# A change to a kernel

A Trainium2 kernel in Tile for eight cores. Each change is traced through the code before it is run; then its result is given, and at the end why.

## The reference

~~~python
import numpy as np
import jax
import jax.numpy as jnp
def _softmax(x, axis=-1):
    return jax.nn.softmax(x, axis=axis)
def _gelu(x):
    return jax.nn.gelu(x, approximate=True)
def _silu(x):
    return jax.nn.silu(x)
def _sigmoid(x):
    return jax.nn.sigmoid(x)
def _layernorm(x, axis=-1, eps=1e-05):
    m = jnp.mean(x, axis=axis, keepdims=True)
    v = jnp.var(x, axis=axis, keepdims=True)
    return (x - m) / jnp.sqrt(v + eps)
def _scatter_add(tgt, idx, src, axis=0):
    return tgt.at[idx].add(src)
def _segment_sum(src, seg, n):
    return jax.ops.segment_sum(src, seg, n)
kernel_name = 'mk_cond_resid_d2_seqx_r8_57bb48'
def setup_float32(seed: int=0):
    np.random.seed(seed)
    _w = jnp.asarray
    def _rec_inputs():
        import jax
        import jax.numpy as jnp
        _rk = jax.random.key(0)
        x = -0.0002071 + 1 * jax.random.normal(jax.random.fold_in(_rk, 1), (128, 32, 128), jnp.float32)
        _lenS = 32 - jax.random.randint(jax.random.fold_in(_rk, 7), (128,), 0, max(1, 32 // 4) + 1, jnp.int32)
        _lenS2 = 32 - jax.random.randint(jax.random.fold_in(_rk, 8), (128,), 0, max(1, 32 // 4) + 1, jnp.int32)
        cond_8 = jax.random.uniform(jax.random.fold_in(_rk, 11), (128, 8), jnp.float32, 0.0, 0.983423)
        return (x, cond_8)
    x, cond_8 = _rec_inputs()
    def _L0_cond_setup():
        import jax, jax.numpy as jnp
        import numpy as np
        R = 16
        ALPHA = 32.0
        SCALING = ALPHA / R
        key = jax.random.key(0)
        ks = jax.random.split(key, 6)
        B, T, C, O, E = (16, 1500, 128, 128, 8)
        x = jax.random.normal(ks[0], (B, T, C), dtype=jnp.float32)
        w = jax.random.uniform(ks[1], (B, E), dtype=jnp.float32)
        W_base = jax.random.normal(ks[2], (O, C), dtype=jnp.float32) * 0.02
        b_base = jax.random.normal(ks[3], (O,), dtype=jnp.float32) * 0.02
        As = jax.random.normal(ks[4], (E, R, C), dtype=jnp.float32) * 0.02
        Bs = jax.random.normal(ks[5], (E, O, R), dtype=jnp.float32) * 0.02
        return {'x': x, 'w': w, 'W_base': W_base, 'b_base': b_base, 'As': As, 'Bs': Bs}
    _L0_cond_all = _L0_cond_setup()
    _L0_cond_in = {k: v for k, v in _L0_cond_all.items() if k in ('W_base', 'b_base', 'As', 'Bs')}
    del _L0_cond_all
    def _L1_cond_setup():
        import jax, jax.numpy as jnp
        import numpy as np
        TOP_K = 2
        NUM_MOE_LAYERS = 12
        def _gemma_mlp(x, gate_w, up_w, down_w):
            g = jnp.einsum('bsh,hi->bsi', x, gate_w)
            u = jnp.einsum('bsh,hi->bsi', x, up_w)
            return jnp.einsum('bsi,ih->bsh', jax.nn.gelu(g, approximate=True) * u, down_w)
        key = jax.random.key(0)
        ks = jax.random.split(key, 8)
        B, S, H, I, E = (32, 32, 128, 512, 8)
        std = 0.02
        return {'x': jax.random.normal(ks[0], (B, S, H), jnp.float32), 'router_logits': jax.random.normal(ks[1], (B, E), jnp.float32), 'skill_gate': jax.random.normal(ks[2], (E, H, I), jnp.float32) * std, 'skill_up': jax.random.normal(ks[3], (E, H, I), jnp.float32) * std, 'skill_down': jax.random.normal(ks[4], (E, I, H), jnp.float32) * std, 'shared_gate': jax.random.normal(ks[5], (H, I), jnp.float32) * std, 'shared_up': jax.random.normal(ks[6], (H, I), jnp.float32) * std, 'shared_down': jax.random.normal(ks[7], (I, H), jnp.float32) * std}
    _L1_cond_all = _L1_cond_setup()
    _L1_cond_in = {k: v for k, v in _L1_cond_all.items() if k in ('skill_gate', 'skill_up', 'skill_down', 'shared_gate', 'shared_up', 'shared_down')}
    del _L1_cond_all
    return {'x': x, 'cond_8': cond_8, 'L0_cond_W_base': _L0_cond_in['W_base'], 'L0_cond_b_base': _L0_cond_in['b_base'], 'L0_cond_As': _L0_cond_in['As'], 'L0_cond_Bs': _L0_cond_in['Bs'], 'L1_cond_skill_gate': _L1_cond_in['skill_gate'], 'L1_cond_skill_up': _L1_cond_in['skill_up'], 'L1_cond_skill_down': _L1_cond_in['skill_down'], 'L1_cond_shared_gate': _L1_cond_in['shared_gate'], 'L1_cond_shared_up': _L1_cond_in['shared_up'], 'L1_cond_shared_down': _L1_cond_in['shared_down']}
def reference_float32(x, cond_8, L0_cond_W_base, L0_cond_b_base, L0_cond_As, L0_cond_Bs, L1_cond_skill_gate, L1_cond_skill_up, L1_cond_skill_down, L1_cond_shared_gate, L1_cond_shared_up, L1_cond_shared_down):
    import jax
    import jax.numpy as jnp
    def _L0_cond_ref(x, w, W_base, b_base, As, Bs):
        import jax, jax.numpy as jnp
        import numpy as np
        R = 16
        ALPHA = 32.0
        SCALING = ALPHA / R
        out = jnp.einsum('btc,oc->bto', x, W_base) + b_base
        h = jnp.einsum('btc,erc->bter', x, As)
        lora = jnp.einsum('bter,eor,be->bto', h, Bs, w)
        return out + lora * SCALING
    def _L1_cond_ref(x, router_logits, skill_gate, skill_up, skill_down, shared_gate, shared_up, shared_down):
        import jax, jax.numpy as jnp
        import numpy as np
        TOP_K = 2
        NUM_MOE_LAYERS = 12
        def _gemma_mlp(x, gate_w, up_w, down_w):
            g = jnp.einsum('bsh,hi->bsi', x, gate_w)
            u = jnp.einsum('bsh,hi->bsi', x, up_w)
            return jnp.einsum('bsi,ih->bsh', jax.nn.gelu(g, approximate=True) * u, down_w)
        B = x.shape[0]
        E = skill_gate.shape[0]
        rw = jax.nn.softmax(router_logits.astype(jnp.float32), axis=-1)
        w, sel = jax.lax.top_k(rw, TOP_K)
        w = w / w.sum(axis=-1, keepdims=True)
        w = w.astype(x.dtype)
        scale = 1.0 / NUM_MOE_LAYERS
        w = scale * w + (1.0 - scale) * jax.lax.stop_gradient(w)
        dense_w = jnp.zeros((B, E), x.dtype).at[jnp.arange(B)[:, None], sel].add(w)
        def step(acc, params):
            g, u, d, we = params
            return (acc + we[:, None, None] * _gemma_mlp(x, g, u, d), None)
        out, _ = jax.lax.scan(step, jnp.zeros_like(x), (skill_gate, skill_up, skill_down, dense_w.T))
        out = out + _gemma_mlp(x, shared_gate, shared_up, shared_down)
        return out
    x = x + _L0_cond_ref(x, cond_8, L0_cond_W_base, L0_cond_b_base, L0_cond_As, L0_cond_Bs)
    x = x + _L1_cond_ref(x, cond_8, L1_cond_skill_gate, L1_cond_skill_up, L1_cond_skill_down, L1_cond_shared_gate, L1_cond_shared_up, L1_cond_shared_down)
    return x
_drawn_inputs = setup_float32
def setup_float32(seed=0):
    import zlib
    import numpy as np
    out = dict(_drawn_inputs(seed))
    spreads = {}
    factors = {'L0_cond_b_base': 2.833,
     'L1_cond_skill_gate': 6.463,
     'L1_cond_skill_up': 6.396,
     'L1_cond_skill_down': 6.392,
     'L1_cond_shared_gate': 4.607,
     'L1_cond_shared_up': 4.525,
     'L1_cond_shared_down': 4.523}
    for name, (base, spread) in spreads.items():
        noise = np.random.default_rng([zlib.crc32(name.encode()), seed]).standard_normal(out[name].shape)
        drawn = base * np.exp(spread * noise) if base else spread * noise
        out[name] = jnp.asarray(drawn.astype(out[name].dtype))
    for name, factor in factors.items():
        out[name] = (out[name] * factor).astype(out[name].dtype)
    return out
def setup_inputs():
    return {k: jnp.asarray(v).astype(jnp.bfloat16) for k, v in setup_float32(0).items()}
def reference(**inputs):
    out = reference_float32(**{k: v.astype(jnp.float32) for k, v in inputs.items()})
    return jax.tree.map(lambda v: v.astype(jnp.bfloat16), out)
~~~

## The kernel

This version passes the check below.

~~~python
from contextlib import ExitStack
import ml_dtypes
import numpy as np
import concourse.bass as bass
import concourse.tile as tile
from concourse import mybir
from concourse.dve_ops import TENSOR_TENSOR_REDUCE
from concourse.libnrt import PhysicalAddress
from concourse.masks import make_identity
from concourse.replica_groups import get_dma_mask_from_physical, logical_to_physical_core_id
BF = mybir.dt.bfloat16
F32 = mybir.dt.float32
I32 = mybir.dt.int32
U32 = mybir.dt.uint32
U16 = mybir.dt.uint16
ACT = mybir.ActivationFunctionType
ALU = mybir.AluOpType
AX = mybir.AxisListType
ET = mybir.EngineType
R8 = ("core_b", "core_a", "hbm")
SLOT = [0, 1, 4, 5, 2, 3, 6, 7]
def input_shard_spec():
    return {"x": (R8, None, None), "cond_8": (R8, None)}
def _table():
    t = np.zeros((16, 321), np.float32)
    t[:, 177:193] = np.eye(16)
    for s in range(16):
        t[s, 0:128] = 16.0 * ((np.arange(128) % 16) == s)
        t[s, 128:144] = s < np.arange(16)
        t[s, 128 + s] = -100.0
        t[s, 144] = s
        t[s, 193:321] = (np.arange(128) // 8) == s
    t[:, 145:153] = np.arange(8)
    t[:, 153:161] = 16 * np.arange(8) + 100
    t[:, 161:177] = np.arange(16) - 100
    return t.astype(ml_dtypes.bfloat16)
def kernel(tc: tile.TileContext, ins: dict, outs: list) -> None:
    nc = tc.nc
    out = outs[0]
    x, cond = ins["x"], ins["cond_8"]
    table = nc.inline_tensor(_table(), name="route_table")
    with (
        tc.sbuf_pool(name="const", bufs=1) as cp,
        tc.sbuf_pool(name="wts", bufs=1) as wp,
        tc.sbuf_pool(name="act", bufs=1) as ap,
        tc.sbuf_pool(name="work", bufs=5) as kp,
        tc.psum_pool(name="pg", bufs=3) as pg,
        tc.psum_pool(name="pu", bufs=3) as pu,
        tc.psum_pool(name="py", bufs=2) as py,
        tc.manual_schedule(),
        ExitStack() as es,
    ):
        xtok = ap.tile([128, 4, 128], BF, name="xtok")
        nc.sync.dma_start(out=xtok[:].rearrange("p j f -> p (j f)"),
                          in_=x[:, :, :].rearrange("s t f -> (s t f)").rearrange("(p f) -> p f", p=128))
        as_ = cp.tile([128, 128], BF, name="as_")
        nc.sync.dma_start(out=as_[:], in_=ins["L0_cond_As"][:, :, :].rearrange("e r c -> (e r) c"))
        cond16 = cp.tile([16, 8], BF, name="cond16")
        nc.scalar.dma_start(out=cond16[:], in_=cond[:, :])
        bs = cp.tile([128, 8, 16], BF, name="bs")
        nc.scalar.dma_start(out=bs[:], in_=ins["L0_cond_Bs"][:, :, :].rearrange("e o r -> o e r"))
        nc.scalar.preload_act_table(ACT.Gelu_apprx_tanh)
        ct = cp.tile([16, 321], BF, name="ct")
        nc.gpsimd.dma_start(out=ct[:], in_=table[:, :])
        wb = cp.tile([128, 128], BF, name="wb")
        nc.gpsimd.dma_start(out=wb[:], in_=ins["L0_cond_W_base"][:, :])
        bb = cp.tile([128, 1], BF, name="bb")
        nc.gpsimd.dma_start(out=bb[:], in_=ins["L0_cond_b_base"][:].rearrange("(p o) -> p o", o=1))
        ident = cp.tile([128, 128], BF, name="ident")
        make_identity(nc, ident[:])
        sg = wp.tile([128, 512], BF, name="sg")
        su = wp.tile([128, 512], BF, name="su")
        sd = wp.tile([128, 4, 128], BF, name="sd")
        WG = [wp.tile([128, 2, 512], BF, name=f"wg{j}") for j in range(4)]
        WU = [wp.tile([128, 2, 512], BF, name=f"wu{j}") for j in range(4)]
        WD = [wp.tile([128, 2, 4, 128], BF, name=f"wd{j}") for j in range(4)]
        def ldg(t, n, j):
            nc.sync.dma_start(out=t[j][:], in_=ins[n][2 * j:2 * j + 2].rearrange("e h i -> h e i"))
        def ldd(j):
            (nc.gpsimd if j == 3 else nc.sync).dma_start(out=WD[j][:].rearrange("p e c h -> p e (c h)"),
                              in_=ins["L1_cond_skill_down"][2 * j:2 * j + 2].rearrange("e (p c) h -> p e (c h)", c=4))
        nc.sync.dma_start(out=sg[:], in_=ins["L1_cond_shared_gate"][:, :])
        ldg(WG, "L1_cond_skill_gate", 0)
        nc.sync.dma_start(out=su[:], in_=ins["L1_cond_shared_up"][:, :])
        ldg(WU, "L1_cond_skill_up", 0)
        ldd(0)
        for j in range(1, 4):
            ldg(WG, "L1_cond_skill_gate", j)
            ldg(WU, "L1_cond_skill_up", j)
            if j < 3:
                ldd(j)
        zz = cp.tile([128, 512], BF, name="zz")
        nc.vector.memset(zz[:], 0.0)
        oneb = cp.tile([16, 128], BF, name="oneb")
        nc.vector.memset(oneb[:], 1.0)
        ci = [cp.tile([128, 2], U16, name=f"ci{b}") for b in range(4)]
        for t in ci[2:]:
            nc.vector.memset(t[:], 0)
        xbuf = ap.tile([128, 1024 + 512 + 1024], BF, name="xbuf")
        nc.gpsimd.memset(xbuf[:, 0:1024].bitcast(F32), 0.0)
        nc.gpsimd.memset(xbuf[:, 1536:2560].bitcast(F32), 0.0)
        nc.gpsimd.dma_start(out=sd[:], in_=ins["L1_cond_shared_down"][:, :].rearrange("(p c) h -> p c h", c=4))
        x1T = xbuf[:, 1024:1536]
        ypad0 = ap.tile([128, 1056], BF, name="ypad0")
        yr = [ap.tile([128, m * 32], BF, name=f"y{b}") for b, m in enumerate((65, 34, 17, 17))]
        ypad1 = ap.tile([128, 1056], BF, name="ypad1")
        nc.vector.memset(ypad0[:].bitcast(F32), 0.0)
        nc.vector.memset(yr[0][:].bitcast(F32), 0.0)
        PIECES = [(1, 1, 0), (4, 2, 0), (2, 2, 0), (6, 2, 0), (1, 1, 1), (4, 2, 1), (2, 2, 1), (6, 2, 1)]
        got = [ap.tile([128, m, 256], BF, name=f"got{s0}{h}") for s0, m, h in PIECES]
        wm = pu.tile([128, 512], F32, name="wm", tag="u")
        def warm(n, w=512):
            for i in range(n):
                nc.tensor.matmul(wm[:, 0:w], lhsT=zz[:, 0:128], rhs=zz[:, 0:w], start=True, stop=True)
        warm(5)
        regs = {}
        for en, vs in ((nc.tensor, (1,)), (nc.scalar, (1,)), (nc.vector, (1,))):
            regs[en.engine] = {v: en.to_reg(v) for v in vs}
        cf = cp.tile([16, 8], F32, name="cf")
        nc.vector.tensor_copy(cf[:], cond16[:])
        crep = cp.tile([16, 8, 16], BF, name="crep")
        nc.vector.tensor_copy(crep[:], cond16[:].unsqueeze(2).to_broadcast([16, 8, 16]))
        m8 = cp.tile([16, 8], F32, name="m8")
        nc.vector.max(out=m8[:], in_=cf[:])
        ix = cp.tile([16, 8], U32, name="ix")
        nc.vector.max_index(out=ix[:], in_max=m8[:], in_values=cf[:])
        tps = [pg.tile([128, 2, 128], BF, name=f"tp{i}", tag="g") for i in range(2)]
        tqa = pg.tile([128, 128], BF, name="tqa", tag="g")
        pr = py.tile([128, 512], F32, name="pr", tag="y")
        main = [py.tile([128, 2, 128], F32, name="main0", tag="y")]
        l0w = [cp.tile([128, 128], BF, name=f"l0w{i}") for i in range(3)]
        xTt = [ap.tile([128, 2, 128], BF, name=f"xT{i}") for i in range(2)]
        xTh = [t[:].rearrange("p j t -> p (j t)") for t in xTt]
        for j in range(2):
            nc.tensor.transpose(tps[0][:, j, :], xtok[:, j, :], ident[:])
        nc.tensor.transpose(tqa[:], as_[:], ident[:])
        for j in range(2):
            nc.tensor.transpose(tps[1][:, j, :], xtok[:, 2 + j, :], ident[:])
        nc.tensor.matmul(pr[:, 16:32], lhsT=crep[:].rearrange("s e r -> s (e r)"), rhs=ident[0:16, 0:16], start=True, stop=True)
        def l0_x(j):
            nc.tensor.matmul(main[0][:, j, :], lhsT=xtok[:, j, :], rhs=ident[:], start=(j == 0), stop=False, skip_group_check=True)
        l0_x(0)
        nc.vector.tensor_copy(xTt[0][:], tps[0][:])
        nc.scalar.copy(l0w[0][:], tqa[:])
        nc.scalar.copy(xTt[1][:], tps[1][:])
        w2 = cp.tile([128, 16], F32, name="w2")
        nc.vector.tensor_scalar_mul(w2[:], pr[:, 16:32], 2.0)
        ixr = cp.tile([16, 2], F32, name="ixr")
        nc.vector.tensor_copy(ixr[:], ix[:, 0:2])
        ixf = cp.tile([16, 2], F32, name="ixf")
        nc.vector.tensor_tensor(out=ixf[:, 0:1], in0=ixr[:, 0:1], in1=ixr[:, 1:2], op=ALU.min)
        nc.vector.tensor_tensor(out=ixf[:, 1:2], in0=ixr[:, 0:1], in1=ixr[:, 1:2], op=ALU.max)
        tqw = pu.tile([128, 128], BF, name="tqw", tag="u")
        ph = [pu.tile([128, 512], F32, name=f"ph{i}", tag="u") for i in range(2)]
        tqb = pg.tile([128, 128], BF, name="tqb", tag="g")
        main.append(pg.tile([128, 2, 128], F32, name="main1", tag="g"))
        for i in range(2):
            nc.tensor.matmul(ph[i][:, 0:256], lhsT=l0w[0][:], rhs=xTh[i], start=True, stop=True)
            if i == 0:
                nc.tensor.transpose(tqw[:], wb[:], ident[:])
                nc.scalar.copy(l0w[1][:], tqw[:])
        l0_x(1)
        nc.tensor.transpose(tqb[:], bs[:].rearrange("o e r -> o (e r)"), ident[:])
        nc.scalar.copy(l0w[2][:], tqb[:])
        hts = [ap.tile([128, 2, 16, 8], BF, name=f"hts{i}") for i in range(2)]
        def lora(i):
            nc.vector.tensor_tensor(out=hts[i][:], in0=ph[i][:, 0:256].rearrange("p (j s t) -> p j s t", j=2, t=8),
                                    in1=w2[:].unsqueeze(1).unsqueeze(3).to_broadcast([128, 2, 16, 8]), op=ALU.mult)
        lora(0)
        lt = cp.tile([16, 2], F32, name="lt")
        mk = cp.tile([16, 2, 8], BF, name="mk")
        nc.vector.tensor_tensor(out=mk[:], in0=ct[:, 145:153].unsqueeze(1).to_broadcast([16, 2, 8]),
                                in1=ixf[:].unsqueeze(2).to_broadcast([16, 2, 8]), op=ALU.is_equal)
        lora(1)
        nc.vector.tensor_tensor(out=lt[:, 0:1], in0=ixr[:, 0:1], in1=ixr[:, 1:2], op=ALU.is_lt)
        mm = cp.tile([16, 8], BF, name="mm")
        nc.gpsimd.tensor_add(mm[:], mk[:, 0, :], mk[:, 1, :])
        d01 = cp.tile([16, 2], F32, name="d01")
        nc.gpsimd.tensor_sub(d01[:, 0:1], m8[:, 0:1], m8[:, 1:2])
        nc.gpsimd.tensor_sub(d01[:, 1:2], m8[:, 1:2], m8[:, 0:1])
        nc.gpsimd.tensor_scalar(out=lt[:, 1:2], in0=lt[:, 0:1], scalar1=2.0, scalar2=-1.0, op0=ALU.mult, op1=ALU.add)
        dd = cp.tile([16, 2], F32, name="dd")
        nc.gpsimd.tensor_scalar(out=dd[:], in0=d01[:], scalar1=lt[:, 1:2], scalar2=None, op0=ALU.mult)
        for i in range(2):
            nc.tensor.matmul(main[i][:].rearrange("p j t -> p (j t)"), lhsT=l0w[1][:], rhs=xTh[i], start=(i == 1), stop=False, skip_group_check=True)
        bbf = cp.tile([128, 1], F32, name="bbf")
        nc.scalar.copy(bbf[:], bb[:])
        x1h = x1T.rearrange("p (t h j) -> p h j t", h=2, j=2)
        def l0_end(i):
            nc.tensor.matmul(main[i][:].rearrange("p j t -> p (j t)"), lhsT=l0w[2][:], rhs=hts[i][:].rearrange("p j s t -> p (j s t)"),
                             start=False, stop=True, skip_group_check=True)
        l0_end(0)
        nc.scalar.activation(out=x1h[:, 0], in_=main[0][:], func=ACT.Identity, bias=bbf[:], scale=1.0)
        th = cp.tile([16, 2], F32, name="th")
        nc.scalar.activation(out=th[:], in_=dd[:], func=ACT.Tanh, scale=0.5)
        wk = cp.tile([16, 3], BF, name="wk")
        nc.gpsimd.tensor_scalar(out=wk[:, 0:2], in0=th[:], scalar1=0.5, scalar2=0.5, op0=ALU.mult, op1=ALU.add)
        w6 = cp.tile([16, 2], F32, name="w6")
        nc.gpsimd.tensor_tensor(out=w6[:], in0=wk[:, 0:2], in1=mk[:, :, 6], op=ALU.mult)
        nc.gpsimd.tensor_add(wk[:, 2:3], w6[:, 0:1], w6[:, 1:2])
        l0_end(1)
        nc.vector.scalar_tensor_tensor(out=x1h[:, 1], in0=main[1][:], scalar=bbf[:], in1=xTt[1][:], op0=ALU.add, op1=ALU.add)
        nc.tensor.matmul(pr[0:16, 0:8], lhsT=ct[:, 128:144], rhs=mm[:], start=True, stop=True)
        nc.tensor.matmul(pr[:, 8:16], lhsT=oneb[:], rhs=mm[:], start=True, stop=True)
        oo = cp.tile([16, 8, 16], BF, name="oo")
        nc.vector.tensor_tensor(out=oo[:], in0=pr[0:16, 0:8].unsqueeze(2).to_broadcast([16, 8, 16]),
                                in1=ct[:, 161:177].unsqueeze(1).to_broadcast([16, 8, 16]), op=ALU.is_equal)
        cnt = cp.tile([1, 8], I32, name="cnt")
        nc.vector.tensor_scalar(out=cnt[:], in0=pr[0:1, 8:16], scalar1=1.0, scalar2=32.0, op0=ALU.max, op1=ALU.mult)
        sr = cp.tile([16, 8], F32, name="sr")
        nc.vector.tensor_add(sr[:], pr[0:16, 0:8], ct[:, 153:161])
        pd = cp.tile([16, 2, 8], F32, name="pd")
        nc.gpsimd.tensor_tensor(out=pd[:], in0=mk[:], in1=sr[:].unsqueeze(1).to_broadcast([16, 2, 8]), op=ALU.mult)
        s6 = cp.tile([16, 1], BF, name="s6")
        nc.gpsimd.tensor_tensor(out=s6[:], in0=mm[:, 6:7], in1=sr[:, 6:7], op=ALU.mult)
        pi = py.tile([128, 256], F32, name="pi", tag="y")
        xl = cp.tile([16, 8], BF, name="xl")
        xi = cp.tile([128, 8], U16, name="xi")
        sl = cp.tile([128, 3], I32, name="sl")
        wt = cp.tile([128, 3], F32, name="wt")
        xs = [ap.tile([128, 2, 16, 32], BF, name=f"xs{j}") for j in range(4)]
        def xgather(j):
            nc.gpsimd.indirect_copy(xs[j][:].rearrange("p e s t -> p (e s t)").bitcast(F32).rearrange("p (n t) -> p n t", t=16),
                                    x1T.bitcast(F32).rearrange("p (s t) -> p s t", t=16), xi[:, 2 * j:2 * j + 2], i_know_this_is_slow=True)
        def lists_x():
            nc.tensor.matmul(pi[:, 0:8], lhsT=ct[:, 0:128], rhs=xl[:], start=True, stop=True)
            nc.tensor.matmul(pi[:, 64:66], lhsT=ct[:, 0:128], rhs=sid[:], start=True, stop=True)
            nc.tensor.matmul(pi[:, 66:67], lhsT=ct[:, 0:128], rhs=s6[:], start=True, stop=True)
            nc.tensor.matmul(pi[:, 32:35], lhsT=ct[:, 193:321], rhs=wk[:], start=True, stop=True)
            nc.vector.tensor_copy(xi[:], pi[:, 0:8])
            nc.vector.tensor_copy(sl[:], pi[:, 64:67])
            for j in range(4):
                xgather(j)
        def lists_clamp():
            nc.gpsimd.tensor_scalar(out=ci[0][:], in0=sl[:, 0:2], scalar1=1024, scalar2=None, op0=ALU.min)
            cm = cp.tile([128, 2], I32, name="cm")
            nc.gpsimd.tensor_scalar(out=cm[:], in0=sl[:, 0:2], scalar1=-1008, scalar2=0, op0=ALU.add, op1=ALU.max)
            nc.gpsimd.tensor_scalar(out=ci[1][:], in0=cm[:], scalar1=528, scalar2=None, op0=ALU.min)
            for b, o in ((2, -1520), (3, -1776)):
                nc.gpsimd.tensor_scalar(out=ci[b][:, 0:1], in0=sl[:, 4 - b:5 - b], scalar1=o, scalar2=0, op0=ALU.add, op1=ALU.max)
        def loads(eng_type):
            _, vals = nc.values_load_multi_w_load_instructions(
                cnt[0:1, 0:8], engines=[eng_type], min_val=1, max_val=512,
                skip_runtime_bounds_check_because="counts are clamped to 1..16 where they are computed")
            return vals
        shp = {}
        def shapes(en):
            one = (regs[en.engine][1],) * 2
            vals = loads(en.engine)
            shp[en.engine] = []
            for e in range(0, 8, 4):
                sr_ = [en.shape_register(e + i) for i in range(4)]
                en.move_shape(sr_, [[(one[0], vals[e + i]), one, one, one] for i in range(4)])
                shp[en.engine].extend(sr_)
        hs = ap.tile([128, 4, 512], BF, name="hs")
        x1v = x1T.rearrange("p (t h j) -> p h j t", h=2, j=2)
        hsv = hs[:].rearrange("p c (t h j) -> p c h j t", h=2, j=2)
        base = {}
        def base_mm(c):
            if c < 0:
                base[0] = py.tile([128, 2, 2, 128], F32, name="base", tag="y")
            for h in range(2):
                for j in range(2):
                    nc.tensor.matmul(base[0][:, h, j, :], lhsT=x1v[:, h, j] if c < 0 else hsv[:, c, h, j], rhs=ident[:] if c < 0 else sd[:, c, :],
                                     start=(c < 0 and h == 0 and j == 0), stop=(c == 3), skip_group_check=True)
        units = [("s", c) for c in range(4)] + [(e, c) for e in range(8) for c in range(4)]
        n = len(units)
        G, U, GE, HH, Y = {}, {}, {}, {}, {}
        def dyn(t, e, en):
            return t.shape_from_register(shp[en.engine][e])
        x1H, hs0 = (t.rearrange("p (t h j) -> p h t j", h=2, j=2) for t in (x1T, hs[:, 0, :]))
        def th2(t):
            return t[:, 0:256].rearrange("p (t j) -> p t j", j=2)
        def mm_gu(i, P, pool, tag, W, ws):
            if i >= n:
                return
            e, c = units[max(i, 0)]
            P[i] = pool.tile([128, 512], F32, name=tag + "_e", tag=tag)
            if i < 1:
                nc.tensor.matmul(th2(P[i]), lhsT=ws[:, bass.ds(0, 128, step=4)], rhs=x1H[:, i + 1], start=True, stop=True)
            elif e == "s":
                nc.tensor.matmul(P[i][:], lhsT=ws[:, bass.ds(c, 128, step=4)], rhs=x1T, start=True, stop=True)
            else:
                nc.tensor.matmul(dyn(P[i][:], e, nc.tensor), lhsT=W[e // 2][:, e % 2, bass.ds(c, 128, step=4)],
                                 rhs=dyn(xs[e // 2][:, e % 2].rearrange("p s t -> p (s t)"), e, nc.tensor), start=True, stop=True)
        def mm_g(i):
            mm_gu(i, G, pg, "g", WG, sg)
        def mm_u(i):
            mm_gu(i, U, pu, "u", WU, su)
        def gelu(i):
            e, c = units[max(i, 0)]
            GE[i] = kp.tile([128, 512], BF, name="ge_e", tag="ge")
            o, v = GE[i][:], G[i][:]
            if i < 1:
                o, v = o[:, 0:256], v[:, 0:256]
            elif e != "s":
                o, v = dyn(o, e, nc.scalar), dyn(v, e, nc.scalar)
            nc.scalar.activation(out=o, in_=v, func=ACT.Gelu_apprx_tanh)
        def mul(i):
            e, c = units[max(i, 0)]
            if i < 1:
                nc.vector.tensor_tensor(out=hs0[:, i + 1], in0=th2(GE[i]), in1=th2(U[i]), op=ALU.mult)
                return
            if e == "s":
                nc.vector.tensor_tensor(out=hs[:, c, :], in0=GE[i][:], in1=U[i][:], op=ALU.mult)
                return
            HH[i] = kp.tile([128, 512], BF, name="hh", tag="hh")
            nc.vector.custom_op(TENSOR_TENSOR_REDUCE, out=dyn(HH[i][:], e, nc.vector), in0=dyn(U[i][:], e, nc.vector),
                                in1=dyn(GE[i][:], e, nc.vector), s0=0.0, s1=1.0)
        def mm_d(i):
            if i < 0 or units[i][0] == "s":
                return
            e, c = units[i]
            if c == 0:
                Y[e] = py.tile([128, 512], F32, name="yps", tag="y")
            nc.tensor.matmul(dyn(Y[e][:], e, nc.tensor), lhsT=WD[e // 2][:, e % 2, c, :], rhs=dyn(HH[i][:], e, nc.tensor), start=(c == 0), stop=(c == 3))
        def yev(e):
            t, o = (yr[0], 512 * e) if e < 4 else (yr[1], 32 + 512 * (e - 4)) if e < 6 else (yr[e - 4], 32)
            nc.scalar.activation(out=dyn(t[:, o:o + 512], e, nc.scalar), in_=dyn(Y[e][:], e, nc.scalar), func=ACT.Identity)
        yg = [ap.tile([128, m, 32], BF, name=f"yg{b}") for b, m in enumerate((32, 32, 17, 17))]
        def ygather(b):
            nc.gpsimd.indirect_copy(yg[b][:].rearrange("p n t -> p (n t)").bitcast(F32).rearrange("p (n t) -> p n t", t=16),
                                    yr[b][:].bitcast(F32).rearrange("p (s t) -> p s t", t=16), ci[b][:], i_know_this_is_slow=True)
        fin = {}
        def combine(b, k, h):
            v = yg[b][:, 0:32 if b < 2 else 16].rearrange("p (k s) (q h j) -> p k h j (s q)", s=16, h=2, j=2)
            if (k, h) not in fin:
                pool, tag = (pu, "u") if k == 1 or k + h == 3 else (pg, "g")
                fin[k, h] = pool.tile([128, 2, 128], F32, name=f"fin{k}{h}", tag=tag)
            for j in range(2):
                nc.tensor.matmul(fin[k, h][:, j, :], lhsT=v[:, k if b < 2 else 0, h, j], rhs=ident[:], start=(b in (0, 2) and j == 0),
                                 stop=(b == (1, 3, 2)[k]), skip_group_check=True)
        mm_g(-1)
        mm_u(-1)
        mm_g(0)
        for e in range(8):
            nc.tensor.matmul(pi[0:16, 16 + e:17 + e], lhsT=oo[:, e, :], rhs=ct[:, 144:145], start=True, stop=True)
        mm_g(1)
        mm_u(0)
        for i in (-1, 0):
            gelu(i)
        mul(-1)
        nc.vector.tensor_copy(xl[:], pi[0:16, 16:24])
        sid = cp.tile([16, 2], BF, name="sid")
        with nc.allow_low_precision(reason="slot ids are integers below 128: exact in bf16"):
            nc.vector.tensor_reduce(out=sid[:], in_=pd[:], axis=AX.X, op=ALU.add)
        mul(0)
        mm_g(2)
        lists_x()
        mm_u(1)
        mm_u(2)
        coll = es.enter_context(tc.collective(replica_groups=[list(range(8))], shared_outs=[t[:] for t in got], sems=8))
        for t in yr[1:] + [ypad1]:
            nc.gpsimd.memset(t[:].bitcast(F32), 0.0)
        lists_clamp()
        ldd(3)
        shapes(nc.tensor)
        bsb = ap.tile([128, 512], F32, name="bsb")
        for i in range(n):
            if i == 3:
                shapes(nc.vector)
            if i == 4:
                shapes(nc.scalar)
            if i:
                gelu(i)
                mul(i)
            if i == 1:
                mm_u(3)
                base_mm(0)
            mm_g(i + 3)
            if i > 1:
                mm_u(i + 2)
            mm_d(i - 1)
            if i >= 11 and i % 4 == 3:
                yev(i // 4 - 2)
            if i == 0:
                base_mm(-1)
            if i in (2, 3, 4):
                base_mm(i - 1)
            if i == 3:
                nc.scalar.copy(wt[:], pi[:, 32:35])
            if i in (7, 9):
                nc.scalar.copy(bsb[:, 128 * (i - 7):128 * (i - 5)], base[0][:, (i - 7) // 2].rearrange("p j f -> p (j f)"))
            if i in (23, 31):
                ygather(i // 31)
            if i >= n - 3:
                combine(*((0, 0, 0), (0, 1, 0), (1, 0, 0))[i - n + 3])
        mm_d(n - 1)
        ygather(2)
        yev(7)
        ygather(3)
        osb = ap.tile([128, 2, 256], BF, name="osb")
        tmp = [ap.tile([128, 256], F32, name=f"tmp{i}") for i in range(6)]
        for b, k, h in ((1, 1, 0), (0, 0, 1), (1, 0, 1), (2, 2, 0), (2, 2, 1), (0, 1, 1), (1, 1, 1), (3, 1, 0), (3, 1, 1)):
            combine(b, k, h)
        def axpy(o, k, h, prev):
            nc.vector.scalar_tensor_tensor(out=o, in0=fin[k, h][:].rearrange("p j f -> p (j f)"), scalar=wt[:, k:k + 1], in1=prev, op0=ALU.mult, op1=ALU.add)
        axpy(tmp[0][:], 0, 0, bsb[:, 0:256])
        axpy(tmp[1][:], 2, 0, tmp[0][:])
        axpy(osb[:, 0, :], 1, 0, tmp[1][:])
        for i, k in ((2, 0), (3, 2)):
            nc.scalar.activation(out=tmp[i][:], in_=fin[k, 1][:].rearrange("p j f -> p (j f)"), func=ACT.Identity, scale=wt[:, k:k + 1])
        nc.gpsimd.tensor_add(tmp[4][:], tmp[2][:], tmp[3][:])
        axpy(tmp[5][:], 1, 1, bsb[:, 256:512])
        nc.vector.tensor_add(osb[:, 1, :], tmp[5][:], tmp[4][:])
        ov = out[:, :, :].rearrange("b t f -> (b t f)").rearrange("(r p h f) -> h p r f", r=8, p=128, h=2)
        for arm in tc.SwitchCoreId([ET.Pool, ET.SP, ET.Activation]):
            rank = arm.logical % 8
            phys = [logical_to_physical_core_id(arm.logical - rank + r, arm.node_id_4) for r in range(8)]
            masks = [get_dma_mask_from_physical(phys[r], phys[0]) for r in range(8)]
            if rank:
                to = PhysicalAddress.from_phys(phys[0])
                for h in range(2):
                    k, s0 = next((k, s0) for k, (s0, m, ph_) in enumerate(PIECES) if ph_ == h and s0 <= SLOT[rank] < s0 + m)
                    coll.remote_dma(got[k][:, SLOT[rank] - s0, :], osb[:, h, :], remote_sem=coll.sems[k], pid=to.pnc, routing_id=to.rid, dma_engine_mask=masks[rank])
            else:
                nc.gpsimd.dma_start(out=ov[0][:, 0], in_=osb[:, 0, :])
                coll.wait_entry_barrier(synchronizes=[])
                for k, (s0, m, h) in enumerate(PIECES):
                    coll.wait_inc(coll.sems[k], sum(masks[r].bit_count() for r in range(1, 8) if s0 <= SLOT[r] < s0 + m), acquire=[got[k][:]])
                    if k == 1:
                        nc.gpsimd.dma_start(out=ov[1][:, 0], in_=osb[:, 1, :])
                    (nc.gpsimd if k == 4 else nc.sync).dma_start(out=ov[h][:, s0:s0 + m], in_=got[k][:])
        es.close()
~~~

## The check

Each version is built for the chip and then run in the instruction-level simulator with its race detector on. The run must end, and the outputs must be finite and agree with the reference within bounds. A version can fail by a data race, a semaphore race, a deadlock, NaN or inf, wrong values, a read of memory that it has not written, or a refusal by the build. The simulator fills memory that was never written with NaN and refuses most reads of bytes that still belong to an earlier tile. Tile gives a tile its slot at its first write; tiles of one tag take their slots in the order in which the code first writes them, while other ready work may be reordered; a deadlock over slots is found when the kernel is built.

## Change 1, to the kernel above

~~~diff
--- before.py
+++ after.py
@@ -350,10 +350,10 @@
         mm_u(1)
         mm_u(2)
         coll = es.enter_context(tc.collective(replica_groups=[list(range(8))], shared_outs=[t[:] for t in got], sems=8))
+        ldd(3)
         for t in yr[1:] + [ypad1]:
             nc.gpsimd.memset(t[:].bitcast(F32), 0.0)
         lists_clamp()
-        ldd(3)
         shapes(nc.tensor)
         bsb = ap.tile([128, 512], F32, name="bsb")
         for i in range(n):
@@ -371,8 +371,8 @@
             if i > 1:
                 mm_u(i + 2)
             mm_d(i - 1)
-            if i >= 11 and i % 4 == 3:
-                yev(i // 4 - 2)
+            if 11 <= i < 32 and i % 4 == 3 or i == 34:
+                yev((i + 2) // 4 - 3)
             if i == 0:
                 base_mm(-1)
             if i in (2, 3, 4):
~~~

### Trace

1. The hunks:
 - Hunk 1 moves `ldd(3)` from after `lists_clamp()` to directly after the `tc.collective(...)` entry. It touches `WD[3]`, the Pool queue, and the queue position of the memsets of `yr[1]`, `yr[2]`, `yr[3]` and `ypad1` and of the clamps that write `ci`.
 - Hunk 2 replaces the condition and index of the `yev` call. It touches the Activation order, the `"y"` PSUM tag (two slots), `yr`, and the consumers `ygather` and `combine`.

2. Hunk 1, the DMA's operands. `(nc.gpsimd if j == 3 else nc.sync).dma_start(out=WD[j]...` with j = 3 still goes to Pool. Source and destination are both bf16, 128 partitions by 2·4·128 elements, unchanged. The earlier loop has `if j < 3: ldd(j)`, so this remains the only writer of `WD[3]`. Its readers are `mm_d` for e = 6 and 7, through `WD[e // 2]`. Expert 6 starts at unit 4 + 24 = 28, so its first `mm_d` is issued at trip 29. The write precedes it in the code, and the framework generates the semaphore for that dependency. The suspicion of an unwritten read closes there.

3. Does the later start of the memsets or clamps expose anything? Neighbours on Pool are now the four `xgather` calls, the collective entry, the DMA, four memsets and the clamps. The memsets write `yr[1]` to `yr[3]`; the first `yev` into `yr[1]` is e = 4 at trip 27. `ci[0]` is first used by `ygather(0)` at trip 23. Both writers are still issued before the loop. `lists_clamp` reads `sl`, written by `nc.vector.tensor_copy(sl[:], pi[:, 64:67])` in `lists_x`, already issued. No moved instruction crosses a writer or reader of its own bytes: `WD[3]` shares none with `yr`, `ypad1`, `sl` or `ci`.

4. Can the moved DMA block Pool? Its destination is a fresh `bufs=1` weight tile with no earlier reader, so it waits for no tensor work. The Trainium skill's DMA page says that GpSimd DMAs have descriptors made by the Q7 cores, and that Vector work in a two-port mode can starve that. Such starvation lasts only as long as the Vector instruction, so it is delay and not a cycle.

5. Hunk 2, the predicate. `and` binds before `or`: (11 <= i < 32 and i % 4 == 3) or i == 34. True trips are 11, 15, 19, 23, 27, 31 and 34. The index `(i + 2) // 4 - 3` gives:
 - 11: 13 // 4 - 3 = 0.
 - 15: 17 // 4 - 3 = 1.
 - 23: 25 // 4 - 3 = 3.
 - 31: 33 // 4 - 3 = 5.
 - 34: 36 // 4 - 3 = 6.
 
 Trip 35 no longer evacuates. The trailing `yev(7)` is untouched. Each of 0 to 7 occurs once; only expert 6 moves, from 35 to 34.

6. Is `Y[6]` complete at trip 34? Units of expert 6 are 28 to 31. Unit 31 has c = 3, so `stop=(c == 3)`, and it is issued by `mm_d(i - 1)` at trip 32. At trip 34 `mm_d(33)` is a unit of expert 7 and writes `Y[7]`. `yev(6)` therefore follows the whole accumulation group in code and takes a dependency on it. It is not an early read of a partial sum.

7. Slots and banks. `Y[6]` first writes at trip 29, after `Y[4]` was read at 27. `Y[7]` first writes at trip 33, after `yev(5)` at 31. Both rely on unmoved calls. `Y[6]` and `Y[7]` are full-bank tiles in the two `py` slots, so Activation reading one while TensorE writes the other touches different banks, which the Trainium skill's PSUM page allows.

8. Could the new Activation order form a cycle? At trip 34 it is `gelu(34)`, `yev(6)`; then `gelu(35)` at trip 35. `yev(6)` waits for `mm_d(31)`, which needs `HH[31]`, from `gelu(31)` and `mul(31)`, all earlier. On TensorE, `mm_d(31)` at trip 32 precedes the first `combine(0, 0, 0)` at trip 33. The combines at 33 and 34 need `ygather(0)`, and the one at 35 needs `ygather(1)`, which needs `yev(5)`. None needs `yev(6)`. The `fin` slots at 33 and 34 follow `gelu(33)` and `mul(33)`, before `yev(6)`. No back edge arises.

9. Destination and reader: e = 6 gives `yr[2]`, o = 32, ending at 544 = 17·32, in bounds. Its memset came earlier. `ygather(2)` stays after the loop, hence after the new trip 34. `shapes(nc.scalar)` ran at trip 4, so the shape for expert 6 exists.

10. Weighing: no fault was found in either hunk. The riskiest new access is the earlier read of `Y[6]`; it is closed by `mm_d(i - 1)` issuing unit 31 at trip 32. The index arithmetic keeps every expert evacuated exactly once, before its gather. The forecast is a pass.

Verdict before the run: it passes the check (chance of passing: 95 in 100).

### Result

The version passed the check.

## Why change 1 passed

A near version gave wrong values:

~~~text
AssertionError: relative error 3.047429e-01 > 2e-2
assert 0.304742870958835 < 0.02
~~~

From that version to this one:

~~~diff
--- before.py
+++ after.py
@@ -373,5 +373,5 @@
             mm_d(i - 1)
             if 11 <= i < 32 and i % 4 == 3 or i == 34:
-                yev((i + 1) // 4 - 3)
+                yev((i + 2) // 4 - 3)
             if i == 0:
                 base_mm(-1)
~~~

The easiest place to break was expert 6. The plain `i % 4 == 3` sequence would evacuate it at trip 35; the change takes it out of that sequence and gives it trip 34, so the index must be right at 34 as well as at 11 to 31. `yev((i + 2) // 4 - 3)` gives 0 to 5 at trips 11, 15, 19, 23, 27 and 31, and 36 // 4 - 3 = 6 at trip 34. With the trailing `yev(7)`, each expert is evacuated once.

The near version's `(i + 1) // 4 - 3` gives the same 0 to 5, but 35 // 4 - 3 = 5 at trip 34. Expert 5 is copied a second time, to the same place, and `Y[6]` never. `yr[2]` then holds only the zeros of its memset, so `ygather(2)` and `combine(2, 2, ...)` deliver zero for expert 6. That is written, finite memory, so nothing trips until the comparison: 0.3047 against 2e-2.

The earlier read is sound because the last matmul of `Y[6]`, unit 31, is issued by `mm_d(i - 1)` at trip 32, and Tile orders the read behind it. The moved `ldd(3)` shares no bytes with the memsets or clamps it now precedes. The deciding rule comes from the code: each `Y[e]` must be evacuated into `yr` before its gather.

The trace in hindsight. The forecast was right. Step 5 decided it: it evaluated the new index at the exceptional trip 34 and found 6, with each of 0 to 7 occurring once. Steps 6 to 8 closed the remaining risks: the accumulation group ends at trip 32, `Y[6]` and `Y[7]` occupy separate banks, and nothing before `yev(6)` waits on it. The result settles, for the build and the simulator, the doubt in step 8 about a back edge and that in step 3 about the moved DMA's neighbours; it settles nothing about the chip.

To carry over. When one evacuation is moved off a regular loop stride, evaluate the new index expression at the exceptional trip and confirm that every tile is still evacuated exactly once, since a skipped one over a zeroed destination gives only wrong values.
